# A change to a kernel

A Trainium2 kernel in raw Bass. Each change is traced through the code before it is run; then its result is given, and at the end why.

## The inputs

The reference program's inputs, by name, type and shape:

~~~text
x: float32 [2, 2048, 512]
ctx_1024: float32 [2, 128, 512]
mask_Bx1x1xS2_ik0: int32 [2, 1, 1, 128]
mask_1x1xSxS2_ik0: int32 [1, 1, 2048, 128]
g_xattn: float32 [1]
g_ffn: float32 [1]
L0_xattn_Wq: float32 [512, 512]
L0_xattn_bq: float32 [512]
L0_xattn_Wk: float32 [512, 512]
L0_xattn_bk: float32 [512]
L0_xattn_Wv: float32 [512, 512]
L0_xattn_bv: float32 [512]
L0_ffn_router: float32 [512, 8]
L0_ffn_experts_gate: float32 [8, 512, 256]
L0_ffn_experts_up: float32 [8, 512, 256]
L0_ffn_experts_down: float32 [8, 256, 512]
L0_ffn_shared_gate: float32 [512, 512]
L0_ffn_shared_up: float32 [512, 512]
L0_ffn_shared_down: float32 [512, 512]
~~~

## The kernel

This version passes the check below. Parts that the changes do not touch are left out, as marked.

~~~python
from contextlib import ExitStack
import concourse.bass as bass
import numpy as np
from concourse import mybir
F32, F16 = mybir.dt.float32, mybir.dt.float16
I32, U32 = mybir.dt.int32, mybir.dt.uint32
ALU = mybir.AluOpType
ACT = mybir.ActivationFunctionType
AX = mybir.AxisListType
RMAX = bass.bass_isa.ReduceOp.max
P = 128
B, S, E = 2, 2048, 512
T = 128
H, D = 16, 32
NX, DX, DS, TOP = 8, 256, 512, 2
TOK = B * S
NT = TOK // P
EC = E // P
HG = H // EC
REGION = TOK
SLOTS = TOK * TOP // P + NX
LISTS = (NX + 1) * REGION
EPS = 1e-5
MASKED = -1e30
LOWEST = -3e38
X_SCALE = 1024.0
W_TOP = 16384.0
TINY = 2.0 ** -100
EXPONENT = 0x7F800000
def build(nc, x, ctx_t, pad, sub, gates, wq_t, wk_t, wv_t, bq, bk, bv, router, w_gu, w_down, s_gu, s_down, out):
# ... lines 31 to 33 left out
    HALF = NT // B
    x1_dram = nc.dram_tensor("x1_rows", [TOK, E], F32).ap()
    xn_dram = nc.dram_tensor("normed_rows", [TOK, E], F32).ap()
    list_dram = nc.dram_tensor("token_of_row", [LISTS, 1], I32).ap()
    y_dram = nc.dram_tensor("expert_rows", [SLOTS * P, E], F32).ap()
    with ExitStack() as ctx:
        def sb(name, shape, dt=F32):
            return ctx.enter_context(nc.sbuf_tensor(name, shape, dt))
        def sems(names):
            return [ctx.enter_context(nc.semaphore(n)) for n in names.split()]
        bank = [ctx.enter_context(nc.psum_tensor(f"bank{i}", [P, 512], F32)) for i in range(8)]
        GU = NX * EC * 2 * DX
        SGU = EC * 2 * DS
# ... lines 47 to 52 left out
        before = sb("before", [P, P], F16)
        ones = sb("ones", [P, P], F16)
# ... lines 55 to 58 left out
        gate = sb("gate", [P, 2])
# ... lines 60 to 67 left out
        expert_no = sb("expert_no", [P, NX])
        region_at = sb("region_at", [P, NX])
        token_no = sb("token_no", [P, HALF, B], I32)
        zeros_i = sb("zeros_i", [P, LISTS // P], I32)
        seen = sb("seen", [P, NX], F16)
        prob_all = sb("prob_all", [P, NT * TOP])
        row_list = sb("row_list", [P, NT * TOP])
# ... lines 75 to 77 left out
        ARENA = 21 * 1024
        arena = sb("arena", [P, ARENA])
        top = [0]
        def carve(cols):
            top[0] += cols
            assert top[0] <= ARENA, top[0]
            return arena[:, top[0] - cols:top[0]]
# ... lines 85 to 91 left out
        x_in = [carve(E) for _ in range(2)]
        x_res = [carve(E) for _ in range(2)]
        wq_raw = arena[:, top[0] - 4 * E:top[0]]
        xn = [carve(E) for _ in range(2)]
        x_hi, x_lo = carve(E // 2).bitcast(F16), carve(E // 2).bitcast(F16)
        q_t = [carve(E) for _ in range(2)]
        attn = carve(E)
        x1 = [carve(E) for _ in range(2)]
        xn2 = [carve(E) for _ in range(2)]
# ... lines 101 to 108 left out
        stats = [carve(6) for _ in range(2)]
        stats2 = [carve(6) for _ in range(2)]
        mv, mv2 = [carve(2) for _ in range(2)], [carve(2) for _ in range(2)]
        norm, norm2 = [carve(3) for _ in range(2)], [carve(3) for _ in range(2)]
        inv_sum = carve(H)
        logit_top, logit_neg = carve(NX), carve(1)
        r_exp, r_sum, r_inv, r_prob, r_top = carve(NX), carve(1), carve(1), carve(NX), carve(NX)
        r_idx = carve(NX).bitcast(U32)
        r_idxf = carve(TOP)
        first = [carve(NX) for _ in range(2)]
        second = [carve(NX) for _ in range(2)]
        chosen = [carve(NX // 2).bitcast(F16) for _ in range(2)]
        at_row = carve(NX)
        junk = [carve(NX) for _ in range(2)]
        row_f = carve(TOP)
        row_i = [carve(TOP).bitcast(U32) for _ in range(2)]
# ... lines 125 to 158 left out
        x_here, res_here, xn2_out, x1_out, rows_out = (sems(f"{n}0 {n}1") for n in ("x_here", "res_here", "xn2_out", "x1_out", "rows_out"))
# ... lines 160 to 163 left out
        dve_passed, pool_passed, peak_step = sems("dve_passed pool_passed peak_step")
        const_set, pool_set, peak_set, scale_set, prep_hi, prep_lo, kv_mm, kv_set, gate_set = sems(
            "const_set pool_set peak_set scale_set prep_hi prep_lo kv_mm kv_set gate_set")
        ln1_stats, ln1_mv, ln1_eps, ln1_std, ln1_norm, xn_ready = sems("ln1_stats ln1_mv ln1_eps ln1_std ln1_norm xn_ready")
        xt_done, hi_ready, lo_ready, q_done, q_ready = sems("xt_done hi_ready lo_ready q_done q_ready")
        sub_set, mask_half, mask_set = sems("sub_set mask_half mask_set")
        s_done, max_done, shift_done, exp_done, pt_done, pt_ready, av_done, neg_done = sems(
            "s_done max_done shift_done exp_done pt_done pt_ready av_done neg_done")
        inv_done, attn_done = sems("inv_done0 inv_done1"), sems("attn_done0 attn_done1")
        x1_ready, ln2_stats, ln2_mv, ln2_eps, ln2_std, xn2_ready = sems(
            "x1_ready ln2_stats ln2_mv ln2_eps ln2_std xn2_ready")
        x2t_done, x2t_ready, logits_done, logit_shift, r_exp_done, r_inv_done, r_top_done = sems(
            "x2t_done x2t_ready logits_done logit_shift r_exp_done r_inv_done r_top_done")
        r_idx_done, first_done, chosen_done, rank_done, at_row_done, row_f_done, row_ready, tok_ready, seen_done, seen_zero = sems(
            "r_idx_done first_done chosen_done rank_done at_row_done row_f_done row_ready tok_ready seen_done seen_zero")
# ... lines 179 to 184 left out
        def tile(J, v, lag, deep=2, span=2):
            return span * J + (v - lag), span // deep * J + (v - lag) // deep, (v - lag) % deep
        def live(n, total):
            return not isinstance(n, int) or 0 <= n < total
        def need(eng, sem, value):
            if not isinstance(value, int) or value > 0:
                eng.wait_ge(sem, value)
        def hold(eng, passed_by, *waits):
            for sem, value in waits:
                need(eng, sem, value)
            if not all(isinstance(value, int) for _, value in waits):
                eng.sem_inc(passed_by, 1)
        def pipeline(eng, body, total, lag, span=2, beside=None):
            head = (lag + 2 + span - 1) // span
            def written_out(its):
                for it in its:
                    body(it // span, it % span)
                    if beside is not None:
                        beside(it)
            written_out(range(head * span))
            with eng.Fori(head, total // span) as J:
                for v in range(span):
                    body(J, v)
            written_out(range(total, total + lag))
        def group(n, k, of=EC):
            return n * of + k + 1
        RANK_AT = 320
        def rank_before(n):
            return n + 4 if not isinstance(n, int) else min(n + 4, NT)
        LAG1, LAG2, LAG3, SPAN2 = 7, 3, 3, 4
        HEAD1 = (LAG1 + 3) // 2 * 2
        CH = 2048
        chunks = [(gu_raw, gu, i * CH) for i in range(GU // CH)] + [(sgu_raw, sgu, i * CH) for i in range(SGU // CH)]
# ... lines 218 to 220 left out
        STAGES = NX * (DX // P) * E // CH
        stage = [wd[:, i * CH:(i + 1) * CH] for i in range(STAGES)]
        per_tail = -(-len(chunks) // LAG1)
        def chunk_src(i):
            n = GU // CH
            return w_gu_flat[:, i * CH:(i + 1) * CH] if i < n else s_gu_flat[:, (i - n) * CH:(i - n + 1) * CH]
        block = ctx.enter_context(nc.Block())
        @block.sync
        def _(sp):
# ... lines 230 to 234 left out
            sp.dma_start(wq_raw, wq_t.rearrange("p c n -> p (c n)")).then_inc(wq_in, 16)
            sp.wait_ge(prep_lo, 1)
            def body(J, v):
                n, j, u = tile(J, v, 5)
                if live(n, NT):
                    sp.wait_ge(x1_ready, n + 1)
                    sp.dma_start(x1_dram[bass.ds(j * P + u * S, P), :], x1[u]).then_inc(x1_out[u], 16)
                n, j, u = tile(J, v, 6)
                if live(n, NT):
                    sp.wait_ge(xn2_ready, n + 1)
                    sp.dma_start(xn_dram[bass.ds(j * P + u * S, P), :], xn2[u]).then_inc(xn2_out[u], 16)
                n, j, u = tile(J, v, 0)
                if live(n, NT):
                    need(sp, xn_ready, n - 1)
                    sp.dma_start(x_in[u], x_tiles[bass.ds(j + u * HALF, 1)].rearrange("a p d -> (a p) d")).then_inc(x_here[u], 16)
                    if u == 0:
                        need(sp, sub_set, j)
                        sp.dma_start(sub_raw, sub_tiles[bass.ds(j, 1)].rearrange("a p d -> (a p) d")).then_inc(sub_here, 16)
                n, j, u = tile(J, v, 3)
                if live(n, NT):
                    need(sp, x1_ready, n - 1)
                    sp.dma_start(x_res[u], x_tiles[bass.ds(j + u * HALF, 1)].rearrange("a p d -> (a p) d")).then_inc(res_here[u], 16)
            def beside(it):
                if it < NT:
                    return
                for i in range((it - NT) * per_tail + STAGES, min((it - NT + 1) * per_tail + STAGES, len(chunks))):
                    sp.wait_ge(prep_lo, i - STAGES + 2)
                    sp.dma_start(stage[i % STAGES], chunk_src(i)).then_inc(chunk_in[i % STAGES], 16)
# ... lines 263 to 265 left out
            for u in range(2):
                sp.wait_ge(x1_out[u], 16 * HALF)
                sp.wait_ge(xn2_out[u], 16 * HALF)
                sp.wait_ge(rows_out[u], 16 * TOP * HALF)
            sp.wait_ge(plan_ready, 2)
# ... lines 271 to 273 left out
            def body2(J, v):
                s, j, u = tile(J, v, 0, 4, SPAN2)
                if live(s, SLOTS):
                    need(sp, xg_here[u], 16 * j)
                    r = sp.value_load(slot_row[0:1, bass.ds(s, 1)], min_val=0, max_val=LISTS - P)
                    sp.dma_start(id_in[u], list_dram[bass.ds(r, P), :]).then_inc(id_here[u], 16)
# ... lines 280 to 282 left out
            def body3(J, v):
                n, j, u = tile(J, v, 0)
                if live(n, NT):
                    need(sp, ft_done, n - 1)
                    sp.dma_start(f_x[u], xn_dram[bass.ds(j * P + u * S, P), :]).then_inc(f_x_here[u], 16)
                n, j, u = tile(J, v, 1)
                if live(n, NT):
                    need(sp, f_out_ready, n - 1)
                    sp.dma_start(f_x1[u], x1_dram[bass.ds(j * P + u * S, P), :]).then_inc(f_x1_here[u], 16)
            pipeline(sp, body3, NT, LAG3)
        @block.gpsimd
        def _(pool):
# ... lines 295 to 317 left out
            def body(J, v):
                def shift(k):
                    n, j, u = tile(J, v, 3)
                    if live(n, NT):
                        pool.wait_ge(max_done, group(n, k))
                        sc = score[u].rearrange("p (h t) -> p h t", h=H)[:, k * HG:(k + 1) * HG, :]
                        mx = peaks_of[u][:, k * HG:(k + 1) * HG].unsqueeze(2).to_broadcast([P, HG, T])
                        g.tensor_tensor(sc, sc, mx, ALU.subtract).then_inc(shift_done, 1)
                shift(0)
                n, j, u = tile(J, v, 2)
                if live(n, NT):
                    if u == 0:
                        hold(pool, pool_passed, (sub_here, 16 * (j + 1)))
                        g.tensor_scalar(sub_bias, sub_raw, 0.0, MASKED, ALU.is_equal, ALU.mult).then_inc(sub_set, 1)
                    pool.wait_ge(sub_set, j + 1)
                    need(pool, max_done, group(n - 2, EC - 1))
                    g.tensor_tensor(mask_bias[u], sub_bias, pad_keep[:, u, :], ALU.mult).then_inc(mask_half, 1)
                shift(1)
                if live(n, NT):
                    pool.wait_ge(mask_half, n + 1)
                    g.tensor_tensor(mask_bias[u], mask_bias[u], pad_bias[:, u, :], ALU.add).then_inc(mask_set, 1)
                n, j, u = tile(J, v, 0)
                if live(n, NT):
                    hold(pool, pool_passed, (ln1_mv, n + 1))
                    g.tensor_scalar(norm[u][:, 0:1], mv[u][:, 1:2], EPS, None, ALU.add).then_inc(ln1_eps, 1)
                    pool.wait_ge(ln1_eps, n + 1)
                    g.tensor_tensor(norm[u][:, 1:2], norm[u][:, 0:1], half_power[:, :], ALU.pow).then_inc(ln1_std, 1)
                    hold(pool, pool_passed, (ln1_std, n + 1))
                    g.tensor_scalar(norm[u][:, 2:3], mv[u][:, 0:1], norm[u][:, 1:2], -1.0, ALU.mult, ALU.mult).then_inc(ln1_norm, 1)
                shift(2)
                n, j, u = tile(J, v, 4)
                if live(n, NT):
                    hold(pool, pool_passed, (ln2_mv, n + 1))
                    g.tensor_scalar(norm2[u][:, 0:1], mv2[u][:, 1:2], EPS, None, ALU.add).then_inc(ln2_eps, 1)
                    pool.wait_ge(ln2_eps, n + 1)
                    g.tensor_tensor(norm2[u][:, 1:2], norm2[u][:, 0:1], half_power[:, :], ALU.pow).then_inc(ln2_std, 1)
                n, j, u = tile(J, v, 7)
                if live(n, NT):
                    need(pool, rows_out[u], 16 * TOP * j)
                    g.tensor_copy(tok_i[u], token_no[:, :, :].rearrange("p j b -> p (j b)")[:, bass.ds(n, 1)]).then_inc(tok_ready, 1)
                    hold(pool, pool_passed, (tok_ready, n + 1), (row_ready, n + 1))
                    for k in range(TOP):
                        g.indirect_dma_start(list_dram, bass.IndirectOffsetOnAxis(ap=row_i[u][:, k:k + 1], axis=0),
                                             tok_i[u], None).then_inc(rows_out[u], 16)
            def beside(it):
                if it == HEAD1 - 1:
                    pool.wait_ge(peak_set, 2)
                    g.partition_all_reduce(peak_all[:, 1:2], peak[:, 15:16], P, RMAX).then_inc(scale_set, 1)
            pipeline(pool, body, NT, LAG1, beside=beside)
            g.drain().then_inc(pass1_over, 1)
            pool.wait_ge(pass1_over, 4)
            g.iota(step_at, [[P, NT]], base=0, channel_multiplier=0, allow_small_or_imprecise_dtypes=True).then_inc(plan_iota, 1)
            g.iota(below.rearrange("p (e f) -> p e f", e=NX), [[1, NX], [-1, NX]], base=0, channel_multiplier=0,
                   allow_small_or_imprecise_dtypes=True).then_inc(plan_iota, 1)
            g.iota(slot_no, [[1, SLOTS]], base=0, channel_multiplier=0, allow_small_or_imprecise_dtypes=True).then_inc(plan_iota, 1)
            pool.wait_ge(pass1_over, 5)
            def body2(J, v):
                s, j, u = tile(J, v, 0, 4, SPAN2)
                if live(s, SLOTS):
                    hold(pool, pool_passed, (gt_done, s - 3), (id_here[u], 16 * (j + 1)))
                    g.indirect_dma_start(xg[u], None, xn_dram, bass.IndirectOffsetOnAxis(ap=id_in[u], axis=0)).then_inc(xg_here[u], 16)
# ... lines 379 to 381 left out
            def body3(J, v):
                n, j, u = tile(J, v, 0)
                if live(n, NT):
                    need(pool, f_y_here[u], 16 * TOP * j)
                    for k in range(TOP):
                        g.tensor_copy(f_idx[u][k], row_all[:, bass.ds(n * TOP + k, 1)]).then_inc(f_idx_ready, 1)
                    hold(pool, pool_passed, (f_idx_ready, n * TOP + TOP), (f_c2_done, n - 1))
                    for k in range(TOP):
                        g.indirect_dma_start(f_y[u][k], None, y_dram, bass.IndirectOffsetOnAxis(ap=f_idx[u][k], axis=0)).then_inc(f_y_here[u], 16)
            pipeline(pool, body3, NT, LAG3)
        @block.scalar
        def _(act):
# ... lines 394 to 403 left out
            def body(J, v):
                n, j, u = tile(J, v, 2)
                if live(n, NT):
                    act.wait_ge(xt_done, n + 1)
                    need(act, q_done, n)
                    a.activation(x_hi, bank[0][:, :], ACT.Copy, scale=X_SCALE).then_inc(hi_ready, 1)
                def take_probs(k):
                    n, j, u = tile(J, v, 4)
                    if live(n, NT):
                        act.wait_ge(pt_done, group(n, k))
                        need(act, av_done, group(n, k - 2))
                        a.activation(probs_t[k % 2], bank[4 + k % 2][:, :], ACT.Copy).then_inc(pt_ready, 1)
                def exponent(k):
                    n, j, u = tile(J, v, 3)
                    if live(n, NT):
                        act.wait_ge(shift_done, group(n, k, EC - 1))
                        sc = score[u][:, k * HG * T:(k + 1) * HG * T]
                        a.activation(sc, sc, ACT.Exp).then_inc(exp_done, 1)
                take_probs(0)
                take_probs(1)
                n, j, u = tile(J, v, 1)
                if live(n, NT):
                    act.wait_ge(ln1_norm, n + 1)
                    need(act, xt_done, n - 1)
                    a.activation(xn[u], x_in[u], ACT.Identity, scale=norm[u][:, 1:2], bias=norm[u][:, 2:3]).then_inc(xn_ready, 1)
                exponent(0)
                n, j, u = tile(J, v, 6)
                if live(n, NT):
                    act.wait_ge(logit_shift, n + 1)
                    need(act, r_idx_done, n)
                    a.activation(r_exp, bank[1][:, 0:NX], ACT.Exp, bias=logit_neg, accum_out=r_sum).then_inc(r_exp_done, 1)
                exponent(1)
                take_probs(2)
                take_probs(3)
                n, j, u = tile(J, v, 5)
                if live(n, NT):
                    act.wait_ge(x2t_done, n + 1)
                    need(act, logits_done, n)
                    a.activation(xn2_t, bank[1][:, :], ACT.Copy).then_inc(x2t_ready, 1)
                exponent(2)
                n, j, u = tile(J, v, 3)
                if live(n, NT):
                    act.wait_ge(neg_done, n + 1)
                    for h in range(H - HG, H):
                        sc = score[u][:, h * T:(h + 1) * T]
                        last = a.activation(sc, sc, ACT.Exp, bias=peaks_neg[:, h - H + HG:h - H + HG + 1])
                    last.then_inc(exp_done, 1)
                n, j, u = tile(J, v, 2)
                if live(n, NT):
                    act.wait_ge(q_done, n + 1)
                    need(act, s_done, group(n - 2, EC - 1))
                    for c in range(EC):
                        last = a.activation(q_t[u][:, c * P:(c + 1) * P], bank[0][:, c * P:(c + 1) * P], ACT.Identity,
                                            scale=w_back[:, 0:1], bias=bq_s[:, c:c + 1])
                    last.then_inc(q_ready, 1)
            def beside(it):
                if it < NT:
                    return
                if it == NT:
                    act.wait_ge(scale_set, 6)
                for i in range((it - NT) * per_tail, min((it - NT + 1) * per_tail, len(chunks))):
                    _, dst, at = chunks[i]
                    act.wait_ge(chunk_in[i % STAGES], 16 * (i // STAGES + 1))
                    a.activation(dst[:, 0, at:at + CH], stage[i % STAGES], ACT.Copy, scale=w_scale[:, 1:2]).then_inc(prep_hi, 1)
# ... lines 468 to 519 left out
        def _(dve):
# ... lines 521 to 525 left out
            def scale_of(i, at):
                dve.wait_ge(scale_set, at)
                d.tensor_scalar(w_back[:, i:i + 1], peak_all[:, i:i + 1], TINY, None, ALU.max).then_inc(scale_set, 1)
                dve.wait_ge(scale_set, at + 1)
                bits = w_back[:, i:i + 1].bitcast(I32)
                d.tensor_scalar(bits, bits, EXPONENT, None, ALU.bitwise_and).then_inc(scale_step, 1)
                dve.wait_ge(scale_step, 1 + 2 * i)
                d.reciprocal(w_scale[:, i:i + 1], w_back[:, i:i + 1]).then_inc(scale_step, 1)
                dve.wait_ge(scale_step, 2 + 2 * i)
                d.tensor_scalar(w_back[:, i:i + 1], w_back[:, i:i + 1], 1.0 / (W_TOP * X_SCALE), None, ALU.mult)
                d.tensor_scalar(w_scale[:, i:i + 1], w_scale[:, i:i + 1], W_TOP, None, ALU.mult).then_inc(scale_set, 1)
                dve.wait_ge(scale_set, at + 2)
# ... lines 538 to 555 left out
            dve.wait_ge(const_set, 7)
            dve.wait_ge(seen_zero, 1)
            def body(J, v):
                n, j, u = tile(J, v, 5)
                if live(n, NT):
                    dve.wait_ge(ln2_std, n + 1)
                    need(dve, x2t_done, n - 1)
                    need(dve, xn2_out[u], 16 * j)
                    d.tensor_scalar(xn2[u], x1[u], mv2[u][:, 0:1], norm2[u][:, 1:2], ALU.subtract, ALU.mult).then_inc(xn2_ready, 1)
                n, j, u = tile(J, v, 2)
                if live(n, NT):
                    dve.wait_ge(hi_ready, n + 1)
                    d.scalar_tensor_tensor(x_lo, bank[0][:, :], X_SCALE, x_hi, ALU.mult, ALU.subtract).then_inc(lo_ready, 1)
                n, j, u = tile(J, v, 6)
                if live(n, NT):
                    dve.wait_ge(logits_done, n + 1)
                    d.tensor_reduce(logit_neg, bank[1][:, 0:NX], AX.X, ALU.max, negate=True).then_inc(logit_shift, 1)
                def maxima(k):
                    n, j, u = tile(J, v, 3)
                    if live(n, NT):
                        hold(dve, dve_passed, (s_done, group(n, k)), (mask_set, n + 1), (pt_done, group(n - 2, k)))
                        for h in range(HG):
                            hh = k * HG + h
                            last = d.tensor_tensor_reduce(score[u][:, hh * T:(hh + 1) * T], bank[2 + k % 2][:, h * T:(h + 1) * T],
                                                          mask_bias[u], 1.0, LOWEST, ALU.add, ALU.max, peaks_of[u][:, hh:hh + 1])
                        last.then_inc(max_done, 1)
                maxima(0)
                maxima(1)
                n, j, u = tile(J, v, 0)
                if live(n, NT):
                    dve.wait_ge(x_here[u], 16 * (j + 1))
                    d.bn_stats(stats[u], x_in[u]).then_inc(ln1_stats, 1)
                maxima(2)
                if live(n, NT):
                    hold(dve, dve_passed, (ln1_stats, n + 1))
                    d.bn_aggr(mv[u], stats[u]).then_inc(ln1_mv, 1)
                maxima(EC - 1)
                n6, j6, u6 = tile(J, v, 6)
                if live(n6, NT):
                    hold(dve, dve_passed, (r_exp_done, n6 + 1))
                    d.max(r_top, r_exp).then_inc(r_top_done, 1)
                    d.reciprocal(r_inv, r_sum).then_inc(r_inv_done, 1)
                n, j, u = tile(J, v, 3)
                if live(n, NT):
                    dve.wait_ge(max_done, group(n, EC - 1))
                    need(dve, exp_done, group(n - 1, EC - 1))
                    d.tensor_scalar(peaks_neg, peaks_of[u][:, H - HG:H], -1.0, None, ALU.mult).then_inc(neg_done, 1)
                hs = H // 2
                def invert(half):
                    n, j, u = tile(J, v, 4)
                    if live(n, NT):
                        av = bank[6 + half][:, 0:hs * (D + 1)].rearrange("p (h d) -> p h d", h=hs)
                        dve.wait_ge(av_done, group(n, 2 * half + 1))
                        d.reciprocal(inv_sum[:, half * hs:(half + 1) * hs], av[:, :, D]).then_inc(inv_done[half], 1)
                def normalise(half):
                    n, j, u = tile(J, v, 4)
                    if live(n, NT):
                        av = bank[6 + half][:, 0:hs * (D + 1)].rearrange("p (h d) -> p h d", h=hs)
                        inv = inv_sum[:, half * hs:(half + 1) * hs]
                        dve.wait_ge(inv_done[half], n + 1)
                        d.tensor_tensor(attn[:, half * hs * D:(half + 1) * hs * D].rearrange("p (h d) -> p h d", h=hs), av[:, :, 0:D],
                                        inv.unsqueeze(2).to_broadcast([P, hs, D]), ALU.mult).then_inc(attn_done[half], 1)
                invert(0)
                if live(n6, NT):
                    hold(dve, dve_passed, (r_top_done, n6 + 1))
                    d.max_index(r_idx, r_top, r_exp).then_inc(r_idx_done, 1)
                normalise(0)
                if live(n6, NT):
                    dve.wait_ge(r_idx_done, n6 + 1)
                    d.tensor_scalar(first[u6], expert_no[:, :], r_idx[:, 0:1], None, ALU.is_equal)
                    d.tensor_scalar(second[u6], expert_no[:, :], r_idx[:, 1:2], None, ALU.is_equal).then_inc(first_done, 1)
                    dve.wait_ge(r_inv_done, n6 + 1)
                    d.tensor_scalar(prob_all[:, bass.ds(n6 * TOP, TOP)], r_top[:, 0:TOP], r_inv, None, ALU.mult)
                invert(1)
                if live(n6, NT):
                    dve.wait_ge(first_done, n6 + 1)
                    d.tensor_tensor(chosen[u6], first[u6], second[u6], ALU.add).then_inc(chosen_done, 1)
                normalise(1)
                n, j, u = tile(J, v, 4)
                if live(n, NT):
                    dve.wait_ge(res_here[u], 16 * (j + 1))
                    dve.wait_ge(attn_done[0], n + 1)
                    dve.wait_ge(attn_done[1], n + 1)
                    need(dve, x1_out[u], 16 * j)
                    d.scalar_tensor_tensor(x1[u], attn, gate[:, 0:1], x_res[u], ALU.mult, ALU.add).then_inc(x1_ready, 1)
                n7, j7, u7 = tile(J, v, 7)
                if live(n7, NT):
                    dve.wait_ge(rank_done, n7 + 1)
                    dve.wait_ge(av_done, EC * rank_before(n7))
                    d.tensor_tensor(at_row, bank[7][:, RANK_AT:RANK_AT + NX], region_at[:, :], ALU.add).then_inc(at_row_done, 1)
                    d.tensor_tensor(seen[:, :], seen[:, :], chosen[u7], ALU.add).then_inc(seen_done, 1)
                if live(n, NT):
                    dve.wait_ge(x1_ready, n + 1)
                    d.bn_stats(stats2[u], x1[u]).then_inc(ln2_stats, 1)
                if live(n7, NT):
                    dve.wait_ge(at_row_done, n7 + 1)
                    d.tensor_tensor_reduce(junk[0], at_row, first[u7], 1.0, 0.0, ALU.mult, ALU.add, row_f[:, 0:1])
                    d.tensor_tensor_reduce(junk[1], at_row, second[u7], 1.0, 0.0, ALU.mult, ALU.add, row_f[:, 1:2]).then_inc(row_f_done, 1)
                if live(n, NT):
                    hold(dve, dve_passed, (ln2_stats, n + 1))
                    d.bn_aggr(mv2[u], stats2[u]).then_inc(ln2_mv, 1)
                if live(n7, NT):
                    dve.wait_ge(row_f_done, n7 + 1)
                    need(dve, rows_out[u7], 16 * TOP * j7)
                    d.tensor_copy(row_i[u7], row_f).then_inc(row_ready, 1)
                    d.tensor_copy(row_list[:, bass.ds(n7 * TOP, TOP)], row_f)
            def beside(it):
                if it < HEAD1:
                    if it == 0:
                        dve.wait_ge(raw_in, 32)
                    for i in range(it * len(chunks) // HEAD1, (it + 1) * len(chunks) // HEAD1):
                        raw, _, at = chunks[i]
                        last = d.tensor_reduce(peak[:, 1 + i:2 + i], raw[:, at:at + CH], AX.X, ALU.max, apply_absolute_value=True)
                        last.then_inc(peak_step, 1)
                    if it == HEAD1 - 1:
                        dve.wait_ge(peak_step, len(chunks))
                        d.tensor_reduce(peak[:, 15:16], peak[:, 1:1 + len(chunks)], AX.X, ALU.max).then_inc(peak_set, 1)
                    return
                if it == NT:
                    scale_of(1, 4)
                for i in range((it - NT) * per_tail, min((it - NT + 1) * per_tail, len(chunks))):
                    _, dst, at = chunks[i]
                    dve.wait_ge(prep_hi, 2 + i)
                    d.scalar_tensor_tensor(dst[:, 1, at:at + CH], stage[i % STAGES], w_scale[:, 1:2], dst[:, 0, at:at + CH],
                                           ALU.mult, ALU.subtract).then_inc(prep_lo, 1)
# ... lines 681 to 683 left out
            def link(ins):
                steps[0] += 1
                ins.then_inc(plan_step, 1)
                dve.wait_ge(plan_step, steps[0])
# ... lines 688 to 762 left out
        def _(pe):
            t = nc.tensor
            def transposes(dst, src, count):
                for c in range(count):
                    last = t.transpose(dst[:, c * P:(c + 1) * P], src[:, c * P:(c + 1) * P], ident[:, :])
                return last
            def split_product(dst, hi, lo, w_hi, w_lo):
                for c in range(EC):
                    rows = slice(c * P, (c + 1) * P)
                    t.matmul(dst, hi[:, rows], w_hi(c), start=(c == 0), stop=False)
                    t.matmul(dst, hi[:, rows], w_lo(c), start=False, stop=False)
                    last = t.matmul(dst, lo[:, rows], w_hi(c), start=False, stop=(c == EC - 1))
                return last
# ... lines 776 to 789 left out
            def body(J, v):
# ... lines 791 to 795 left out
                def scores(k):
                    n, j, u = tile(J, v, 3)
                    if live(n, NT):
                        pe.wait_ge(q_ready, n + 1)
                        need(pe, max_done, group(n, k - 2))
                        t.matmul(bank[2 + k % 2][:, :], q_t[u][:, k * P:(k + 1) * P], kbd[:, u, k, :],
                                 start=True, stop=True).then_inc(s_done, 1)
                def turn_probs(k):
                    n, j, u = tile(J, v, 4)
                    if live(n, NT):
                        pe.wait_ge(exp_done, group(n, k))
                        need(pe, pt_ready, group(n, k - 2))
                        transposes(bank[4 + k % 2], score[u][:, k * HG * T:(k + 1) * HG * T], HG).then_inc(pt_done, 1)
                def mix_values(k):
                    n, j, u = tile(J, v, 4)
                    if live(n, NT):
                        pe.wait_ge(pt_ready, group(n, k))
                        half = k // 2
                        need(pe, attn_done[half], n)
                        if k == 2:
                            need(pe, at_row_done, n - 3)
                        for h in range(HG):
                            at = (k % 2 * HG + h) * (D + 1)
                            last = t.matmul(bank[6 + half][:, at:at + D + 1], probs_t[k % 2][:, h * P:(h + 1) * P],
                                            vaug[:, u, k * HG + h, :], start=True, stop=True)
                        last.then_inc(av_done, 1)
                def queries(chunks):
                    n, j, u = tile(J, v, 2)
                    if live(n, NT):
                        pe.wait_ge(lo_ready, n + 1)
                        for co in chunks:
                            dst = bank[0][:, co * P:(co + 1) * P]
                            for ci in range(EC):
                                at = ci * E + co * P
                                xs = slice(ci * P, (ci + 1) * P)
                                t.matmul(dst, wq[:, 0, at:at + P], x_hi[:, xs], start=(ci == 0), stop=False)
                                t.matmul(dst, wq[:, 0, at:at + P], x_lo[:, xs], start=False, stop=False)
                                last = t.matmul(dst, wq[:, 1, at:at + P], x_hi[:, xs], start=False, stop=(ci == EC - 1))
                        if chunks[-1] == EC - 1:
                            last.then_inc(q_done, 1)
                turn_probs(0)
                turn_probs(1)
                scores(0)
                scores(1)
                scores(2)
                mix_values(0)
                scores(3)
                mix_values(1)
                turn_probs(2)
                turn_probs(3)
                n, j, u = tile(J, v, 7)
                if live(n, NT):
                    pe.wait_ge(chosen_done, n + 1)
                    need(pe, seen_done, n)
                    need(pe, attn_done[1], rank_before(n) - 1)
                    ranks = bank[7][:, RANK_AT:RANK_AT + NX]
                    t.matmul(ranks, before[:, :], chosen[u], start=True, stop=False)
                    t.matmul(ranks, ones[:, :], seen[:, :], start=False, stop=True).then_inc(rank_done, 1)
                n, j, u = tile(J, v, 5)
                if live(n, NT):
                    pe.wait_ge(xn2_ready, n + 1)
                    need(pe, r_exp_done, n)
                    transposes(bank[1], xn2[u], EC).then_inc(x2t_done, 1)
                queries((0, 1))
                mix_values(2)
                queries((2, 3))
                mix_values(3)
                n, j, u = tile(J, v, 5)
                if live(n, NT):
                    pe.wait_ge(x2t_ready, n + 1)
                    for c in range(EC):
                        last = t.matmul(bank[1][:, 0:NX], xn2_t[:, c * P:(c + 1) * P], router_s[:, c, :],
                                        start=(c == 0), stop=(c == EC - 1))
                    last.then_inc(logits_done, 1)
            pipeline(pe, body, NT, LAG1)
            pe.wait_ge(seen_done, NT)
            pe.wait_ge(q_ready, NT)
            t.matmul(bank[0][:, 0:NX], ones[:, :], seen[:, :], start=True, stop=True).then_inc(counts_done, 1)
            t.drain().then_inc(pass1_over, 1)
            pe.wait_ge(pass1_over, 5)
# ... lines 876 to 939 left out
def kernel(**inputs):
# ... lines 941 to 943 left out
    def rows(w, *lead):
        w = w.reshape(*w.shape[:-2], w.shape[-2] // P, P, w.shape[-1])
        return np.ascontiguousarray(np.moveaxis(w, -2, 0))
    def cols(b):
        return np.ascontiguousarray(b.reshape(EC, P).T)
# ... lines 949 to 970 left out
    args = [nc.dram_tensor(k, v.shape, mybir.dt.from_np(v.dtype), kind="ExternalInput").ap() for k, v in arrays.items()]
    out = nc.dram_tensor("out", (B, S, E), F32, kind="ExternalOutput").ap()
# ... lines 973 to 976 left out
~~~

## The check

Each version is built for the chip and then run in the instruction-level simulator with its race detector on. The run must end, and the outputs must be finite and agree with the reference within bounds. A version can fail by a data race, a semaphore race, a deadlock, NaN or inf, wrong values, a read of memory that it has not written, or a refusal by the build. The simulator fills memory that was never written with NaN and refuses most reads of bytes that still belong to an earlier tile.

## Change 1, to the kernel above

~~~diff
--- before.py
+++ after.py
@@ -208,10 +208,8 @@
             written_out(range(total, total + lag))
         def group(n, k, of=EC):
             return n * of + k + 1
-        RANK_AT = 320
-        def rank_before(n):
-            return n + 4 if not isinstance(n, int) else min(n + 4, NT)
-        LAG1, LAG2, LAG3, SPAN2 = 7, 3, 3, 4
+        RANK_AT = 64
+        LAG1, LAG2, LAG3, SPAN2 = 8, 3, 3, 4
         HEAD1 = (LAG1 + 3) // 2 * 2
         CH = 2048
         chunks = [(gu_raw, gu, i * CH) for i in range(GU // CH)] + [(sgu_raw, sgu, i * CH) for i in range(SGU // CH)]
@@ -235,11 +233,11 @@
             sp.dma_start(wq_raw, wq_t.rearrange("p c n -> p (c n)")).then_inc(wq_in, 16)
             sp.wait_ge(prep_lo, 1)
             def body(J, v):
-                n, j, u = tile(J, v, 5)
+                n, j, u = tile(J, v, 6)
                 if live(n, NT):
                     sp.wait_ge(x1_ready, n + 1)
                     sp.dma_start(x1_dram[bass.ds(j * P + u * S, P), :], x1[u]).then_inc(x1_out[u], 16)
-                n, j, u = tile(J, v, 6)
+                n, j, u = tile(J, v, 7)
                 if live(n, NT):
                     sp.wait_ge(xn2_ready, n + 1)
                     sp.dma_start(xn_dram[bass.ds(j * P + u * S, P), :], xn2[u]).then_inc(xn2_out[u], 16)
@@ -250,7 +248,7 @@
                     if u == 0:
                         need(sp, sub_set, j)
                         sp.dma_start(sub_raw, sub_tiles[bass.ds(j, 1)].rearrange("a p d -> (a p) d")).then_inc(sub_here, 16)
-                n, j, u = tile(J, v, 3)
+                n, j, u = tile(J, v, 4)
                 if live(n, NT):
                     need(sp, x1_ready, n - 1)
                     sp.dma_start(x_res[u], x_tiles[bass.ds(j + u * HALF, 1)].rearrange("a p d -> (a p) d")).then_inc(res_here[u], 16)
@@ -345,13 +343,13 @@
                     hold(pool, pool_passed, (ln1_std, n + 1))
                     g.tensor_scalar(norm[u][:, 2:3], mv[u][:, 0:1], norm[u][:, 1:2], -1.0, ALU.mult, ALU.mult).then_inc(ln1_norm, 1)
                 shift(2)
-                n, j, u = tile(J, v, 4)
+                n, j, u = tile(J, v, 5)
                 if live(n, NT):
                     hold(pool, pool_passed, (ln2_mv, n + 1))
                     g.tensor_scalar(norm2[u][:, 0:1], mv2[u][:, 1:2], EPS, None, ALU.add).then_inc(ln2_eps, 1)
                     pool.wait_ge(ln2_eps, n + 1)
                     g.tensor_tensor(norm2[u][:, 1:2], norm2[u][:, 0:1], half_power[:, :], ALU.pow).then_inc(ln2_std, 1)
-                n, j, u = tile(J, v, 7)
+                n, j, u = tile(J, v, 8)
                 if live(n, NT):
                     need(pool, rows_out[u], 16 * TOP * j)
                     g.tensor_copy(tok_i[u], token_no[:, :, :].rearrange("p j b -> p (j b)")[:, bass.ds(n, 1)]).then_inc(tok_ready, 1)
@@ -421,21 +419,21 @@
                         a.activation(sc, sc, ACT.Exp).then_inc(exp_done, 1)
                 take_probs(0)
                 take_probs(1)
+                n, j, u = tile(J, v, 7)
+                if live(n, NT):
+                    act.wait_ge(logit_shift, n + 1)
+                    need(act, r_idx_done, n)
+                    a.activation(r_exp, bank[1][:, 0:NX], ACT.Exp, bias=logit_neg, accum_out=r_sum).then_inc(r_exp_done, 1)
+                exponent(0)
                 n, j, u = tile(J, v, 1)
                 if live(n, NT):
                     act.wait_ge(ln1_norm, n + 1)
                     need(act, xt_done, n - 1)
                     a.activation(xn[u], x_in[u], ACT.Identity, scale=norm[u][:, 1:2], bias=norm[u][:, 2:3]).then_inc(xn_ready, 1)
-                exponent(0)
-                n, j, u = tile(J, v, 6)
-                if live(n, NT):
-                    act.wait_ge(logit_shift, n + 1)
-                    need(act, r_idx_done, n)
-                    a.activation(r_exp, bank[1][:, 0:NX], ACT.Exp, bias=logit_neg, accum_out=r_sum).then_inc(r_exp_done, 1)
                 exponent(1)
                 take_probs(2)
                 take_probs(3)
-                n, j, u = tile(J, v, 5)
+                n, j, u = tile(J, v, 6)
                 if live(n, NT):
                     act.wait_ge(x2t_done, n + 1)
                     need(act, logits_done, n)
@@ -556,20 +554,6 @@
             dve.wait_ge(const_set, 7)
             dve.wait_ge(seen_zero, 1)
             def body(J, v):
-                n, j, u = tile(J, v, 5)
-                if live(n, NT):
-                    dve.wait_ge(ln2_std, n + 1)
-                    need(dve, x2t_done, n - 1)
-                    need(dve, xn2_out[u], 16 * j)
-                    d.tensor_scalar(xn2[u], x1[u], mv2[u][:, 0:1], norm2[u][:, 1:2], ALU.subtract, ALU.mult).then_inc(xn2_ready, 1)
-                n, j, u = tile(J, v, 2)
-                if live(n, NT):
-                    dve.wait_ge(hi_ready, n + 1)
-                    d.scalar_tensor_tensor(x_lo, bank[0][:, :], X_SCALE, x_hi, ALU.mult, ALU.subtract).then_inc(lo_ready, 1)
-                n, j, u = tile(J, v, 6)
-                if live(n, NT):
-                    dve.wait_ge(logits_done, n + 1)
-                    d.tensor_reduce(logit_neg, bank[1][:, 0:NX], AX.X, ALU.max, negate=True).then_inc(logit_shift, 1)
                 def maxima(k):
                     n, j, u = tile(J, v, 3)
                     if live(n, NT):
@@ -579,20 +563,54 @@
                             last = d.tensor_tensor_reduce(score[u][:, hh * T:(hh + 1) * T], bank[2 + k % 2][:, h * T:(h + 1) * T],
                                                           mask_bias[u], 1.0, LOWEST, ALU.add, ALU.max, peaks_of[u][:, hh:hh + 1])
                         last.then_inc(max_done, 1)
+                hs = H // 2
+                def normalise(half, lag):
+                    n, j, u = tile(J, v, lag)
+                    if live(n, NT):
+                        av = bank[6 + half][:, 0:hs * (D + 1)].rearrange("p (h d) -> p h d", h=hs)
+                        inv = inv_sum[:, half * hs:(half + 1) * hs]
+                        dve.wait_ge(av_done, group(n, 2 * half + 1))
+                        d.reciprocal(inv, av[:, :, D]).then_inc(inv_done[half], 1)
+                        dve.wait_ge(inv_done[half], n + 1)
+                        d.tensor_tensor(attn[:, half * hs * D:(half + 1) * hs * D].rearrange("p (h d) -> p h d", h=hs), av[:, :, 0:D],
+                                        inv.unsqueeze(2).to_broadcast([P, hs, D]), ALU.mult).then_inc(attn_done[half], 1)
+                n0, j0, u0 = tile(J, v, 0)
+                n5, j5, u5 = tile(J, v, 5)
+                n7, j7, u7 = tile(J, v, 7)
+                n8, j8, u8 = tile(J, v, 8)
+                n, j, u = tile(J, v, 2)
+                if live(n, NT):
+                    dve.wait_ge(hi_ready, n + 1)
+                    d.scalar_tensor_tensor(x_lo, bank[0][:, :], X_SCALE, x_hi, ALU.mult, ALU.subtract).then_inc(lo_ready, 1)
+                if live(n7, NT):
+                    dve.wait_ge(logits_done, n7 + 1)
+                    d.tensor_reduce(logit_neg, bank[1][:, 0:NX], AX.X, ALU.max, negate=True).then_inc(logit_shift, 1)
                 maxima(0)
                 maxima(1)
-                n, j, u = tile(J, v, 0)
-                if live(n, NT):
-                    dve.wait_ge(x_here[u], 16 * (j + 1))
-                    d.bn_stats(stats[u], x_in[u]).then_inc(ln1_stats, 1)
+                if live(n8, NT):
+                    dve.wait_ge(rank_done, n8 + 1)
+                    d.tensor_tensor(at_row, bank[1][:, RANK_AT:RANK_AT + NX], region_at[:, :], ALU.add).then_inc(at_row_done, 1)
+                    d.tensor_tensor(seen[:, :], seen[:, :], chosen[u8], ALU.add).then_inc(seen_done, 1)
+                normalise(1, 5)
+                if live(n5, NT):
+                    dve.wait_ge(res_here[u5], 16 * (j5 + 1))
+                    dve.wait_ge(attn_done[0], n5 + 1)
+                    dve.wait_ge(attn_done[1], n5 + 1)
+                    need(dve, x1_out[u5], 16 * j5)
+                    d.scalar_tensor_tensor(x1[u5], attn, gate[:, 0:1], x_res[u5], ALU.mult, ALU.add).then_inc(x1_ready, 1)
+                n, j, u = tile(J, v, 6)
+                if live(n, NT):
+                    dve.wait_ge(ln2_std, n + 1)
+                    need(dve, x2t_done, n - 1)
+                    need(dve, xn2_out[u], 16 * j)
+                    d.tensor_scalar(xn2[u], x1[u], mv2[u][:, 0:1], norm2[u][:, 1:2], ALU.subtract, ALU.mult).then_inc(xn2_ready, 1)
                 maxima(2)
-                if live(n, NT):
-                    hold(dve, dve_passed, (ln1_stats, n + 1))
-                    d.bn_aggr(mv[u], stats[u]).then_inc(ln1_mv, 1)
+                if live(n5, NT):
+                    dve.wait_ge(x1_ready, n5 + 1)
+                    d.bn_stats(stats2[u5], x1[u5]).then_inc(ln2_stats, 1)
                 maxima(EC - 1)
-                n6, j6, u6 = tile(J, v, 6)
-                if live(n6, NT):
-                    hold(dve, dve_passed, (r_exp_done, n6 + 1))
+                if live(n7, NT):
+                    hold(dve, dve_passed, (r_exp_done, n7 + 1))
                     d.max(r_top, r_exp).then_inc(r_top_done, 1)
                     d.reciprocal(r_inv, r_sum).then_inc(r_inv_done, 1)
                 n, j, u = tile(J, v, 3)
@@ -600,65 +618,36 @@
                     dve.wait_ge(max_done, group(n, EC - 1))
                     need(dve, exp_done, group(n - 1, EC - 1))
                     d.tensor_scalar(peaks_neg, peaks_of[u][:, H - HG:H], -1.0, None, ALU.mult).then_inc(neg_done, 1)
-                hs = H // 2
-                def invert(half):
-                    n, j, u = tile(J, v, 4)
-                    if live(n, NT):
-                        av = bank[6 + half][:, 0:hs * (D + 1)].rearrange("p (h d) -> p h d", h=hs)
-                        dve.wait_ge(av_done, group(n, 2 * half + 1))
-                        d.reciprocal(inv_sum[:, half * hs:(half + 1) * hs], av[:, :, D]).then_inc(inv_done[half], 1)
-                def normalise(half):
-                    n, j, u = tile(J, v, 4)
-                    if live(n, NT):
-                        av = bank[6 + half][:, 0:hs * (D + 1)].rearrange("p (h d) -> p h d", h=hs)
-                        inv = inv_sum[:, half * hs:(half + 1) * hs]
-                        dve.wait_ge(inv_done[half], n + 1)
-                        d.tensor_tensor(attn[:, half * hs * D:(half + 1) * hs * D].rearrange("p (h d) -> p h d", h=hs), av[:, :, 0:D],
-                                        inv.unsqueeze(2).to_broadcast([P, hs, D]), ALU.mult).then_inc(attn_done[half], 1)
-                invert(0)
-                if live(n6, NT):
-                    hold(dve, dve_passed, (r_top_done, n6 + 1))
+                if live(n5, NT):
+                    hold(dve, dve_passed, (ln2_stats, n5 + 1))
+                    d.bn_aggr(mv2[u5], stats2[u5]).then_inc(ln2_mv, 1)
+                if live(n7, NT):
+                    hold(dve, dve_passed, (r_top_done, n7 + 1))
                     d.max_index(r_idx, r_top, r_exp).then_inc(r_idx_done, 1)
-                normalise(0)
-                if live(n6, NT):
-                    dve.wait_ge(r_idx_done, n6 + 1)
-                    d.tensor_scalar(first[u6], expert_no[:, :], r_idx[:, 0:1], None, ALU.is_equal)
-                    d.tensor_scalar(second[u6], expert_no[:, :], r_idx[:, 1:2], None, ALU.is_equal).then_inc(first_done, 1)
-                    dve.wait_ge(r_inv_done, n6 + 1)
-                    d.tensor_scalar(prob_all[:, bass.ds(n6 * TOP, TOP)], r_top[:, 0:TOP], r_inv, None, ALU.mult)
-                invert(1)
-                if live(n6, NT):
-                    dve.wait_ge(first_done, n6 + 1)
-                    d.tensor_tensor(chosen[u6], first[u6], second[u6], ALU.add).then_inc(chosen_done, 1)
-                normalise(1)
-                n, j, u = tile(J, v, 4)
-                if live(n, NT):
-                    dve.wait_ge(res_here[u], 16 * (j + 1))
-                    dve.wait_ge(attn_done[0], n + 1)
-                    dve.wait_ge(attn_done[1], n + 1)
-                    need(dve, x1_out[u], 16 * j)
-                    d.scalar_tensor_tensor(x1[u], attn, gate[:, 0:1], x_res[u], ALU.mult, ALU.add).then_inc(x1_ready, 1)
-                n7, j7, u7 = tile(J, v, 7)
+                if live(n8, NT):
+                    dve.wait_ge(at_row_done, n8 + 1)
+                    d.tensor_tensor_reduce(junk[0], at_row, first[u8], 1.0, 0.0, ALU.mult, ALU.add, row_f[:, 0:1])
+                    d.tensor_tensor_reduce(junk[1], at_row, second[u8], 1.0, 0.0, ALU.mult, ALU.add, row_f[:, 1:2]).then_inc(row_f_done, 1)
                 if live(n7, NT):
-                    dve.wait_ge(rank_done, n7 + 1)
-                    dve.wait_ge(av_done, EC * rank_before(n7))
-                    d.tensor_tensor(at_row, bank[7][:, RANK_AT:RANK_AT + NX], region_at[:, :], ALU.add).then_inc(at_row_done, 1)
-                    d.tensor_tensor(seen[:, :], seen[:, :], chosen[u7], ALU.add).then_inc(seen_done, 1)
-                if live(n, NT):
-                    dve.wait_ge(x1_ready, n + 1)
-                    d.bn_stats(stats2[u], x1[u]).then_inc(ln2_stats, 1)
-                if live(n7, NT):
-                    dve.wait_ge(at_row_done, n7 + 1)
-                    d.tensor_tensor_reduce(junk[0], at_row, first[u7], 1.0, 0.0, ALU.mult, ALU.add, row_f[:, 0:1])
-                    d.tensor_tensor_reduce(junk[1], at_row, second[u7], 1.0, 0.0, ALU.mult, ALU.add, row_f[:, 1:2]).then_inc(row_f_done, 1)
-                if live(n, NT):
-                    hold(dve, dve_passed, (ln2_stats, n + 1))
-                    d.bn_aggr(mv2[u], stats2[u]).then_inc(ln2_mv, 1)
-                if live(n7, NT):
-                    dve.wait_ge(row_f_done, n7 + 1)
-                    need(dve, rows_out[u7], 16 * TOP * j7)
-                    d.tensor_copy(row_i[u7], row_f).then_inc(row_ready, 1)
-                    d.tensor_copy(row_list[:, bass.ds(n7 * TOP, TOP)], row_f)
+                    dve.wait_ge(r_idx_done, n7 + 1)
+                    d.tensor_scalar(first[u7], expert_no[:, :], r_idx[:, 0:1], None, ALU.is_equal)
+                    d.tensor_scalar(second[u7], expert_no[:, :], r_idx[:, 1:2], None, ALU.is_equal).then_inc(first_done, 1)
+                    dve.wait_ge(r_inv_done, n7 + 1)
+                    d.tensor_scalar(prob_all[:, bass.ds(n7 * TOP, TOP)], r_top[:, 0:TOP], r_inv, None, ALU.mult)
+                    dve.wait_ge(first_done, n7 + 1)
+                    d.tensor_tensor(chosen[u7], first[u7], second[u7], ALU.add).then_inc(chosen_done, 1)
+                if live(n0, NT):
+                    dve.wait_ge(x_here[u0], 16 * (j0 + 1))
+                    d.bn_stats(stats[u0], x_in[u0]).then_inc(ln1_stats, 1)
+                if live(n8, NT):
+                    dve.wait_ge(row_f_done, n8 + 1)
+                    need(dve, rows_out[u8], 16 * TOP * j8)
+                    d.tensor_copy(row_i[u8], row_f).then_inc(row_ready, 1)
+                    d.tensor_copy(row_list[:, bass.ds(n8 * TOP, TOP)], row_f)
+                if live(n0, NT):
+                    hold(dve, dve_passed, (ln1_stats, n0 + 1))
+                    d.bn_aggr(mv[u0], stats[u0]).then_inc(ln1_mv, 1)
+                normalise(0, 4)
             def beside(it):
                 if it < HEAD1:
                     if it == 0:
@@ -812,8 +801,6 @@
                         pe.wait_ge(pt_ready, group(n, k))
                         half = k // 2
                         need(pe, attn_done[half], n)
-                        if k == 2:
-                            need(pe, at_row_done, n - 3)
                         for h in range(HG):
                             at = (k % 2 * HG + h) * (D + 1)
                             last = t.matmul(bank[6 + half][:, at:at + D + 1], probs_t[k % 2][:, h * P:(h + 1) * P],
@@ -837,32 +824,33 @@
                 turn_probs(1)
                 scores(0)
                 scores(1)
+                mix_values(0)
                 scores(2)
-                mix_values(0)
+                mix_values(1)
                 scores(3)
-                mix_values(1)
                 turn_probs(2)
                 turn_probs(3)
-                n, j, u = tile(J, v, 7)
-                if live(n, NT):
-                    pe.wait_ge(chosen_done, n + 1)
-                    need(pe, seen_done, n)
-                    need(pe, attn_done[1], rank_before(n) - 1)
-                    ranks = bank[7][:, RANK_AT:RANK_AT + NX]
-                    t.matmul(ranks, before[:, :], chosen[u], start=True, stop=False)
-                    t.matmul(ranks, ones[:, :], seen[:, :], start=False, stop=True).then_inc(rank_done, 1)
-                n, j, u = tile(J, v, 5)
+                n, j, u = tile(J, v, 6)
                 if live(n, NT):
                     pe.wait_ge(xn2_ready, n + 1)
                     need(pe, r_exp_done, n)
+                    need(pe, at_row_done, n - 1)
                     transposes(bank[1], xn2[u], EC).then_inc(x2t_done, 1)
                 queries((0, 1))
                 mix_values(2)
                 queries((2, 3))
                 mix_values(3)
-                n, j, u = tile(J, v, 5)
-                if live(n, NT):
-                    pe.wait_ge(x2t_ready, n + 1)
+                n6, j6, u6 = tile(J, v, 6)
+                if live(n6, NT):
+                    pe.wait_ge(x2t_ready, n6 + 1)
+                n, j, u = tile(J, v, 7)
+                if live(n, NT):
+                    pe.wait_ge(chosen_done, n + 1)
+                    need(pe, seen_done, n)
+                    ranks = bank[1][:, RANK_AT:RANK_AT + NX]
+                    t.matmul(ranks, before[:, :], chosen[u], start=True, stop=False)
+                    t.matmul(ranks, ones[:, :], seen[:, :], start=False, stop=True).then_inc(rank_done, 1)
+                if live(n6, NT):
                     for c in range(EC):
                         last = t.matmul(bank[1][:, 0:NX], xn2_t[:, c * P:(c + 1) * P], router_s[:, c, :],
                                         start=(c == 0), stop=(c == EC - 1))
~~~

### Trace

1. The hunks in order.
 - Constants: `RANK_AT` 320 to 64, `LAG1` 7 to 8, `rank_before` removed.
 - SP: x1 store lag 5 to 6, xn2 store 6 to 7, `x_res` load 3 to 4.
 - Pool: norm2 lag 4 to 5, row lists 7 to 8.
 - ACT: `r_exp` to lag 7 and ahead of `exponent(0)`; the `xn2_t` copy to lag 6.
 - DVE: body reordered; `invert` merged into `normalise(half, lag)`, half 1 at lag 5 and half 0 at lag 4; x1 and LN2 statistics at 5, xn2 at 6, router at 7, ranks at 8; `at_row` reads `bank[1]`.
 - PE: `mix_values` drops its `at_row_done` wait and interleaves with `scores`; x2t and logits at lag 6; ranks at lag 7 in `bank[1]`, just before the logits.

2. Loop bounds. NT = 4096/128 = 32. `head` = (8+2+1)//2 = 5, so trips 0..9 are unrolled, 10..31 are the loop and 32..39 the tail. At trip 10 the deepest stage has n8 = 2, which is live. The last trip 39 gives n8 = 31. `HEAD1` = 11//2*2 = 10, as before. There are 16384/2048 + 4096/2048 = 10 chunks; `per_tail` = ceil(10/8) = 2, also as before. Bounds hold.

3. Can `bank[1]` lose ranks before they are read? Let the trip be i. PE writes ranks of tile i-7 after `x2t_ready`, then logits of tile i-6 at columns 0:8. Ranks occupy 64:72. The logits `start=(c == 0)` clears bits over the bank, which the Trainium skill on PSUM says leaves data intact, and the rank group has closed by then. The next overwriter is the transpose at trip i+1, tile i-5, with `need(pe, at_row_done, n - 1)`. That is count i-6, covering tile i-7. Trip 8: n6 = 2 needs count 1, supplied by DVE at trip 8 with n8 = 0. In the tail, trip 38 has no n6; ranks of tile 31 wait `seen_done` 31, which follows `at_row` of tile 30 on DVE. Ranks survive.

4. Can the DVE read of ranks overlap PE writing logits in the same bank? `rank_done` fires before the logits matmuls. DVE first executes `dve.wait_ge(logits_done, n7 + 1)` for tile i-7, whose logits were issued immediately after ranks of tile i-8. At trip 39 n7 is dead, but at trip 38 n6 was dead too, so no logits followed. Closed by the `logits_done` wait.

5. What about ACT on `bank[1]`? The `xn2_t` copy follows x2t, which waits for `at_row_done`; ranks follow `x2t_ready`. The other reader is `a.activation(r_exp, bank[1][:, 0:NX], ...)` for tile i-7, and DVE `at_row` of tile i-8 reads the same bank in the same trip. `r_exp` waits `logit_shift`; `at_row` waits `rank_done`, after `maxima(0)` and `maxima(1)`. Neither maxima wait reaches trip i's `r_exp`: scores 0 and 1 precede `mix_values(0)` on PE, and `exp_done` used there is from the previous trip. So these two reads are unordered. Columns differ and neither writes, so no value can change. The skill's PSUM page does report read against read on one bank and quadrant as a collision on silicon. Whether the race detector counts two reads is not stated. `r_exp` is an 8-column operation released before both maxima, each of which runs four vector instructions over 128 columns, so overlap needs ACT to be late. This remains a possible, not certain, fault.

6. Removed waits for bank 7. `av_done, EC * rank_before` and `need(pe, at_row_done, n - 3)` kept rank reads apart from value matmuls in bank 7; ranks no longer live there. In this body bank 7 now has only `mix_values(2)`, `mix_values(3)` and `normalise(1, 5)`. PE tile i-4 waits `attn_done[1]` >= i-4, covering tile i-5, normalised in DVE trip i. DVE waits `av_done` group(i-5, 3). Bank 6 has the same pairing through `attn_done[0]`. Both directions are covered.

7. Does the split `normalise` corrupt single-buffered `attn`? DVE trip i: half 1 of tile i-5, then x1 of tile i-5 after both `attn_done` waits, then at the end half 0 of tile i-4. The x1 read is retired by `dve.wait_ge(x1_ready, n5 + 1)` before that write. Half 0 of tile i-5 was written at the end of trip i-1. Tile numbers agree.

8. Deadlock search, trip i. PE `mix_values(0)` needs the end of DVE trip i-1 and `take_probs(0)`, first on ACT. DVE `normalise(1, 5)` needs PE trip i-1. xn2 needs pool's `ln2_std` of tile i-6 from trip i-1. Transposes need xn2 and `at_row`, both before `maxima(2)`. `r_exp` needs `logit_shift`, which needs logits of trip i-1 and follows x_lo. DVE `r_exp_done` therefore does not wait on `exponent(0)` or pool. Pool waits `ln1_mv` of tile i before `shift(2)`; DVE before that needs no pool result of this trip beyond the early `mask_set`, since `peaks_neg` needs `exp_done` of tile i-4 from ACT trip i-1. Scores(3) needs `max_done` of k=1 and the two mixes. PE ranks need `chosen_done` of tile i-7, reached on DVE without `x2t_ready`. DVE's last `normalise(0, 4)` needs `mix_values(1)`, earlier on PE. No cycle appears. Lines 791 to 795 are left out; the changed lines do not alter their semaphores.

9. Double buffers. `x1[u5]` waits `x1_out` of tile i-7, stored by SP at trip i-1; xn2 of tile i-6 uses the other parity. `x_res` tile i-4 waits `x1_ready` i-5, so tile i-6 has consumed its slot. xn2 waits `x2t_done` i-7 and `xn2_out`. `first`, `second`, `chosen` of tile n are written at n+7, read at n+8, and rewritten at n+9, after `row_f_done` and `rank_done`. `seen` for ranks of tile i-7 waits `seen_done` i-7, and the DVE add waits `rank_done`. `mv[u0]` is written after `x_here`, which follows `xn_ready` of tile i-2, hence pool's reads. The slots do not collide.

10. Router scratch. ACT's `need(act, r_idx_done, n)` protects `r_exp` and `r_sum`, since the reciprocal precedes `max_index` on DVE. `logit_neg` is rewritten after `logits_done` of tile i-7, which came behind transposes waiting `r_exp_done` i-7, covering tile i-8. Pool uses lag 8 with `row_i[u]`, matching DVE's u8. `row_list` and `prob_all` keep their tile indices. Shapes are unchanged; no space is added.

11. Weighing. No certain fault was found. The riskiest new access is the `bank[1]` rank read: against PE it is closed by `logits_done` and `at_row_done`; against ACT's `r_exp` only the harmlessness of two reads closes it. The forecast is a pass, with a bank conflict as the main remaining risk.

Verdict before the run: it passes the check (chance of passing: 66 in 100).

### Result

The version failed with a data race.

~~~text
PsumBankConflict: PSUM bank conflict (core 0): DVE READ(bank1) and the earlier Activation READ(bank1) both use PSUM bank 1, partitions 0-31, and nothing orders them: the earlier instruction is Activation instruction #103 and engine DVE is only synchronized with Activation instructions through #100.
Prior Instruction I-1403 : ACT Activation wait:S[r_idx_done]>=1 out=[dt.float32@arena_set+20617:[[21504, 128], [1, 8]], dt.float32@arena_set+20625:[[21504, 128], [1, 1]]] in=[dt.float32@bank1_set:[[512, 128], [1, 8]], dt.float32@arena_set+20616:[[21504, 128], [1, 1]], 1, 0] func=ActivationFunctionType.Exp  update:S[r_exp_done]++1
Current Instruction I-2428 : DVE TensorTensor wait:S[rank_done]>=1 out=[dt.float32@arena_set+20693:[[21504, 128], [1, 8]]] in=[dt.float32@bank1_set+64:[[512, 128], [1, 8]], dt.float32@region_at_set:[[8, 128], [1, 8]]] op=AluOpType.add  update:S[at_row_done]++1
~~~

## Trying a fix

Step 5 found this fault: `r_idx_done`>=1 marks I-1403 as `r_exp` of tile 1, `rank_done`>=1 marks I-2428 as `at_row` of tile 0, both trip 8. DVE knows ACT only through #100, not #103. `at_row` must wait for that `r_exp_done`.

~~~diff
--- before.py
+++ after.py
@@ -589,4 +589,6 @@
                 maxima(1)
                 if live(n8, NT):
+                    if live(n7, NT):
+                        dve.wait_ge(r_exp_done, n7 + 1)
                     dve.wait_ge(rank_done, n8 + 1)
                     d.tensor_tensor(at_row, bank[1][:, RANK_AT:RANK_AT + NX], region_at[:, :], ALU.add).then_inc(at_row_done, 1)
~~~

The wait puts the ACT read of `bank[1]` before the rank read of the same trip. `r_exp` needs `logit_shift`, issued earlier on DVE, and `take_probs(0)` and `take_probs(1)`, which rest on the previous trip and early PE work, so no cycle appears. Trip 39 has no `n7` and skips the wait; trip 38 already waited for tile 31. The reverse order is held by `at_row_done` through the transposes. The remaining risk is a later fault that the first one hid. Chance of passing: 82 in 100.

The patched version passed the check.

The pass confirms that waiting for `r_exp_done` before `at_row` removes the conflict and leaves no deadlock or second fault in the run; the patched version was not run on a chip. The patch cures the fault. It gives up the overlap of `r_exp` with `at_row` and the DVE work up to the later `r_exp_done` hold, which from trip 8 on waits for nothing new. `at_row` could instead follow that hold (not run). The try does not name the `x_hi` copy, which also stands before `r_exp` on ACT and waits for `xt_done`, raised in left-out lines; DVE's `x_lo` already waits for that copy earlier in the same trip.

## Why change 1 failed

The rule is in the message and in the Trainium skill's PSUM page: two engines on one bank and quadrant at once collide, reads against reads and disjoint columns included, and colliding reads mostly return wrong data. A chip could raise the error and return wrong data when the two reads overlap; no chip run is given.

Before change 1, ranks lay in bank 7, away from `bank[1]`, which `r_exp` reads.

The trace in hindsight. Step 5 found the exact pair and showed that nothing orders it, then dismissed it: "Columns differ and neither writes, so no value can change." That is false by the PSUM page which the same step cites. It says that read against read raises the error at disjoint columns too, and that colliding readers mostly get wrong data.

The step also leaned on timing, "overlap needs ACT to be late", though no wait holds DVE back until `r_exp` ends, and ACT must first pass `take_probs(0)` and `take_probs(1)`. It left open whether the detector counts two reads; the run shows that it does.

Step 11 repeated the error with "the harmlessness of two reads" and so ranked an unordered pair as a remaining risk. Step 8 has two slips that make no cycle. It calls `take_probs(0)` "first on ACT", but the `x_hi` copy precedes it. It also counts a `mask_set` of this trip, but the `maxima` of tile i-3 wait for one that Pool raised at trip i-1.

The PE orderings of steps 3 and 4 and the counts of step 2 hold on recount. The patched version still has the pair that step 5 named, but ordered.

To carry over. When a change moves a PSUM result into a bank that another engine uses, look for an ordering, by a wait or a chain of waits, between every pair of accesses by two engines to the same bank and 32-partition quadrant, two reads at different columns included. Instructions in between that usually take long enough are not an ordering.
